# A change to a kernel

A Trainium2 kernel in Tile for eight cores. Each change is traced through the code before it is run; then its result is given, and at the end why.

## The inputs

From the reference program:

~~~python
kernel_name = 'mk_sandwich_d1_jaxref_r8_49f40a'
~~~

The reference program's inputs, by name, type and shape, before any split over the cores:

~~~text
L0_attn_x: bfloat16 [8, 512, 128]
L0_attn_w_qkv: bfloat16 [128, 6144]
L0_attn_w_out: bfloat16 [1024, 128]
L0_ffn_router_W: bfloat16 [128, 15]
L0_ffn_router_b: bfloat16 [15]
L0_ffn_sW1: bfloat16 [128, 128]
L0_ffn_sb1: bfloat16 [128]
L0_ffn_sW2: bfloat16 [128, 128]
L0_ffn_sb2: bfloat16 [128]
L0_ffn_eW1: bfloat16 [15, 128, 128]
L0_ffn_eb1: bfloat16 [15, 128]
L0_ffn_eW2: bfloat16 [15, 128, 128]
L0_ffn_eb2: bfloat16 [15, 128]
~~~

## The kernel

This version passes the check below.

~~~python
from contextlib import ExitStack
import concourse.bass as bass
import concourse.tile as tile
from concourse import mybir
from concourse.masks import make_identity
from concourse.kernels.custom_comms.mesh import tile_mesh_allgather_device
F32 = mybir.dt.float32
BF = mybir.dt.bfloat16
AF = mybir.ActivationFunctionType
ALU = mybir.AluOpType
AX = mybir.AxisListType
GROUPS = [list(range(8))]
ALL8 = ("core_a", "core_b", "hbm")
P = 128
NB = 4
H = 8
E = 15
SCALE = 128 ** -0.5
EPS = 1e-5
BIG = 1e30
def input_shard_spec():
    return {
        "L0_attn_x": (ALL8, None, None),
        "L0_attn_w_out": (ALL8, None),
    }
def kernel(tc, ins, outs):
    with ExitStack() as es:
        _body(tc, ins, outs, es)
def _body(tc, ins, outs, es):
    nc = tc.nc
    out = outs[0]
    x_in = ins["L0_attn_x"]
    wqkv = ins["L0_attn_w_qkv"]
    cst = es.enter_context(tc.tile_pool(name="cst", bufs=1))
    wk = es.enter_context(tc.tile_pool(name="wk", bufs=4))
    st = es.enter_context(tc.tile_pool(name="st", bufs=4))
    ps_s = es.enter_context(tc.tile_pool(name="ps_s", bufs=4, space=bass.MemoryType.PSUM))
    ps_e = es.enter_context(tc.tile_pool(name="ps_e", bufs=2, space=bass.MemoryType.PSUM))
    ps_c = es.enter_context(tc.tile_pool(name="ps_c", bufs=2, space=bass.MemoryType.PSUM))
    def mm_tile(shape, dt=F32, name="c"):
        return ps_c.tile(shape, dt, name=name, tag="c")
    def e_tile(shape, dt=F32, name="e"):
        return ps_e.tile(shape, dt, name=name, tag="e")
    def s_tile(shape, dt=F32, name="s"):
        return ps_s.tile(shape, dt, name=name, tag="s")
    x_sb = cst.tile([P, NB, 128], BF, name="x_sb")
    xv = x_in[0].rearrange("(b p) d -> p b d", p=P)
    nc.sync.dma_start(x_sb[:, 0:2, :], xv[:, 0:2, :])
    nc.scalar.dma_start(x_sb[:, 2:4, :], xv[:, 2:4, :])
    pid = nc.scalar.partition_id()
    wqu = cst.tile([P, 2, H * 128], BF, name="wqu")
    nc.sync.dma_start(wqu[:], wqkv[:, 0:2 * 1024].rearrange("k (t e) -> k t e", t=2))
    wown = cst.tile([P, 3, 128], BF, name="wown")
    nc.scalar.dma_start(
        wown[:],
        wqkv[:, 3072:6144].rearrange("k (t e) -> k t e", t=3)[:, :, bass.ds(pid * 128, 128)],
    )
    wvu = cst.tile([P, H * 128], BF, name="wvu")
    nc.sync.dma_start(wvu[:], wqkv[:, 2 * 1024:3 * 1024])
    wo = cst.tile([P, 128], BF, name="wo")
    nc.sync.dma_start(wo[:], ins["L0_attn_w_out"][:, :])
    b1r = cst.tile([E + 1, 128], BF, name="b1r")
    b2r = cst.tile([E + 1, 128], BF, name="b2r")
    rw = cst.tile([P, E], BF, name="rw")
    rb = cst.tile([1, E], BF, name="rb")
    w1 = cst.tile([P, E + 1, 128], BF, name="w1")
    w2 = cst.tile([P, E + 1, 128], BF, name="w2")
    ident = cst.tile([P, P], BF, name="ident")
    make_identity(nc, ident[:])
    nident = cst.tile([P, P], BF, name="nident")
    nc.gpsimd.tensor_scalar(nident[:], ident[:], -1.0, None, ALU.mult)
    ones = cst.tile([1, P], BF, name="ones")
    nc.vector.memset(ones[:], 1.0)
    mneg = cst.tile([P, NB, 128], BF, name="mneg")
    nc.gpsimd.memset(mneg[:], 0.0)
    nc.gpsimd.affine_select(mneg[:], mneg[:], pattern=[[0, NB], [-1, 128]], compare_op=ALU.is_gt, fill=-BIG, base=0, channel_multiplier=1)
    epst = cst.tile([P, 1], F32, name="epst")
    nc.vector.memset(epst[:], EPS)
    vo = cst.tile([P, NB, H, 130], BF, name="vo")
    nc.gpsimd.memset(vo[:, :, :, 128:130], 1.0)
    tl0 = nc.scalar.preload_act_table_set("natural_log_exp_and_others")
    def ln_scale(src, nb):
        stats = st.tile([P, nb, 6], F32, name="stats")
        mv = st.tile([P, nb, 2], F32, name="mv")
        for b in range(nb):
            nc.vector.bn_stats(stats[:, b, :], src(b))
        for b in range(nb):
            nc.vector.bn_aggr(mv[:, b, :], stats[:, b, :])
        lnv = st.tile([P, nb], F32, name="lnv")
        rstd = st.tile([P, nb], F32, name="rstd")
        nc.scalar.activation(lnv[:], mv[:, :, 1], AF.Ln, bias=epst[:])
        last = nc.scalar.activation(rstd[:], lnv[:], AF.Exp, scale=-0.5)
        return mv, rstd, last
    def ln_apply(dst, src, mv, rstd, nb):
        for b in range(nb):
            nc.vector.tensor_scalar(dst(b), src(b), mv[:, b, 0:1], rstd[:, b:b + 1], ALU.subtract, ALU.mult)
    wuT = cst.tile([P, 2, H * 128], BF, name="wuT")
    au = cst.tile([P, H * 128], BF, name="au")
    for g in range(2):
        gs = slice(g * 512, (g + 1) * 512)
        wuT_ps = s_tile([P, 2, 512], BF, "wuT_ps")
        for t in range(2):
            for k in range(4):
                nc.tensor.transpose(wuT_ps[:, t, k * 128:(k + 1) * 128], wqu[:, t, (g * 4 + k) * 128:(g * 4 + k + 1) * 128], ident[:])
        if g == 0:
            nc.vector.tensor_copy(wuT[:, :, gs], wuT_ps[:])
        else:
            nc.scalar.copy(wuT[:, :, gs], wuT_ps[:])
    xn = cst.tile([P, NB, 128], BF, name="xn")
    mv, rstd, last = ln_scale(lambda b: x_sb[:, b, :], NB)
    ln_apply(lambda b: xn[:, b, :], lambda b: x_sb[:, b, :], mv, rstd, NB)
    with tc.issue_after(last.ins):
        tl1 = nc.scalar.preload_act_table_set("silu_and_others")
    xnT_ps = mm_tile([P, 512], BF, "xnT_ps")
    for b in range(NB):
        nc.tensor.transpose(xnT_ps[:, b * 128:(b + 1) * 128], xn[:, b, :], ident[:])
    xnT = cst.tile([P, 512], BF, name="xnT")
    nc.vector.tensor_copy(xnT[:], xnT_ps[:])
    def make_au(g):
        gs = slice(g * 512, (g + 1) * 512)
        f = mm_tile([P, 512], F32, "f")
        for k in range(4):
            hs = slice((g * 4 + k) * 128, (g * 4 + k + 1) * 128)
            nc.tensor.matmul(f[:, k * 128:(k + 1) * 128], wuT[:, 0, hs], wuT[:, 1, hs], start=True, stop=True)
        with tc.issue_after(tl1.ins):
            nc.scalar.activation(au[:, gs], f[:], AF.Copy, scale=SCALE)
    make_au(0)
    wT_ps = mm_tile([P, 3, 128], BF, "wT_ps")
    for k in range(3):
        nc.tensor.transpose(wT_ps[:, k, :], wown[:, k, :], ident[:])
    wT = cst.tile([P, 3, 128], BF, name="wT")
    nc.vector.tensor_copy(wT[:], wT_ps[:])
    f_ps = mm_tile([P, 2, 128], F32, "f_ps")
    nc.tensor.matmul(f_ps[:, 0, :], wT[:, 0, :], wT[:, 1, :], start=True, stop=True)
    nc.tensor.matmul(f_ps[:, 1, :], wT[:, 2, :], wo[:], start=True, stop=True)
    mine = cst.tile([P, 2 * 128], BF, name="mine")
    nc.vector.tensor_scalar(mine[:, :128], f_ps[:, 0, :], SCALE, None, ALU.mult)
    nc.vector.tensor_copy(mine[:, 128:], f_ps[:, 1, :])
    every = cst.tile([P, H, 2 * 128], BF, name="every")
    tile_mesh_allgather_device(tc, every[:], mine[:], "R p f -> S p R f", replica_groups=GROUPS)
    make_au(1)
    def behind(t):
        nc.gpsimd.tensor_copy(t, every[0:1, 0, 0:1])
    behind(w1[0:1, 0, 0:1])
    behind(w2[0:1, 0, 0:1])
    behind(b1r[0:1, 0:1])
    nc.sync.dma_start(b1r[:E, :], ins["L0_ffn_eb1"][:, :])
    nc.sync.dma_start(b1r[E:E + 1, :], ins["L0_ffn_sb1"][None, :])
    nc.sync.dma_start(w1[:, :E, :], ins["L0_ffn_eW1"][:, :, :].rearrange("e d h -> d e h"))
    nc.sync.dma_start(w1[:, E, :], ins["L0_ffn_sW1"][:, :])
    nc.sync.dma_start(rw[:], ins["L0_ffn_router_W"][:, :])
    nc.sync.dma_start(rb[:], ins["L0_ffn_router_b"][None, :])
    nc.sync.dma_start(b2r[:E, :], ins["L0_ffn_eb2"][:, :])
    nc.sync.dma_start(b2r[E:E + 1, :], ins["L0_ffn_sb2"][None, :])
    nc.sync.dma_start(w2[:, :E, :], ins["L0_ffn_eW2"][:, :, :].rearrange("e d h -> d e h"))
    nc.sync.dma_start(w2[:, E, :], ins["L0_ffn_sW2"][:, :])
    vu = cst.tile([P, NB, H * 128], BF, name="vu")
    quT = cst.tile([P, H, 512], BF, name="quT")
    qT = cst.tile([P, H, 512], BF, name="qT")
    silT = cst.tile([P, H, 512], BF, name="silT")
    def copy_on(eng, dst, src):
        if eng == "act":
            with tc.issue_after(tl1.ins):
                nc.scalar.copy(dst, src)
        else:
            nc.vector.tensor_copy(dst, src)
    def proj(dst, w, h, eng, tile):
        m = tile([P, 512])
        nc.tensor.matmul(m[:], w, xnT[:], start=True, stop=True)
        copy_on(eng, dst[:, h, :], m[:])
    def qu_of(hp):
        for h in (2 * hp, 2 * hp + 1):
            proj(quT, au[:, h * 128:(h + 1) * 128], h, "dve", e_tile)
    def q_of(hp):
        for h in (2 * hp, 2 * hp + 1):
            proj(qT, every[:, h, 0:128], h, "dve", e_tile)
    def vu_of(hp, eng):
        hs = slice(hp * 256, hp * 256 + 256)
        for c in range(2):
            m = e_tile([P, 2, 256])
            for b in range(2):
                nc.tensor.matmul(m[:, b, :], xnT[:, (2 * c + b) * 128:(2 * c + b + 1) * 128], wvu[:, hs], start=True, stop=True)
            copy_on(eng, vu[:, 2 * c:2 * c + 2, hs], m[:])
    def v_of(b, eng):
        for g in range(2):
            m = mm_tile([P, 4, 128])
            nc.tensor.matmul(m[:], xnT[:, b * 128:(b + 1) * 128], every[:, g * 4:(g + 1) * 4, 128:256], start=True, stop=True)
            copy_on(eng, vo[:, b, g * 4:(g + 1) * 4, 0:128], m[:])
    def z_of(h):
        z = s_tile([P, 512])
        nc.tensor.matmul(z[:], ident[:], mneg[:], start=True, stop=False)
        for b in range(NB):
            sl = slice(b * 128, (b + 1) * 128)
            nc.tensor.matmul(z[:, sl], xnT[:, sl], quT[:, h, sl], start=False, stop=b == NB - 1)
        la = wk.tile([P, 512], BF, name="la")
        with tc.issue_after(tl1.ins):
            nc.scalar.activation(la[:], z[:], AF.Tanh, scale=0.5)
        la2 = wk.tile([P, 512], BF, name="la2")
        nc.vector.tensor_scalar(la2[:], la[:], 1.0, None, ALU.add)
        return la2
    def su_of(h, la3):
        su = s_tile([P, 512])
        for b in range(NB):
            sl = slice(b * 128, (b + 1) * 128)
            nc.tensor.matmul(su[:, sl], vu[:, b, h * 128:(h + 1) * 128], la3[:, sl], start=True, stop=True)
        sil = wk.tile([P, 512], BF, name="sil")
        with tc.issue_after(tl1.ins):
            last_silu = nc.scalar.activation(sil[:], su[:], AF.Silu, scale=0.5)
        nc.gpsimd.affine_select(silT[:, h, :], sil[:], pattern=[[0, NB], [1, 128]], compare_op=ALU.is_ge, fill=BIG, base=0, channel_multiplier=-1)
        return last_silu
    la = [None] * H
    qu_of(0)
    la[0] = z_of(0)
    vu_of(0, "act")
    la[1] = z_of(1)
    qu_of(1)
    for hp in range(4):
        h0 = 2 * hp
        if hp < 3:
            la[h0 + 2] = z_of(h0 + 2)
            vu_of(hp + 1, "act" if hp < 1 else "dve")
        su_of(h0, la[h0])
        if hp < 3:
            la[h0 + 3] = z_of(h0 + 3)
        if hp < 2:
            qu_of(hp + 2)
        last_silu = su_of(h0 + 1, la[h0 + 1])
    for hp in range(4):
        q_of(hp)
        v_of(hp, "act")
    with tc.issue_after(last_silu.ins):
        tl2 = nc.scalar.preload_act_table_set("natural_log_exp_and_others")
    es.enter_context(tc.issue_after(tl2.ins))
    def sil_sub(dst, h, b):
        nc.tensor.matmul(dst, nident[:], silT[:, h, b * 128:(b + 1) * 128], start=False, stop=True)
    NH = [4, 2, 1, 1]
    pT = [cst.tile([P, H // NH[i], i + 1, NH[i], 128], BF, name=f"pT{i}") for i in range(NB)]
    def scores(i):
        n = NH[i]
        for g in range(H // n):
            s = s_tile([P, i + 1, n, 128], name="s")
            hs = slice(g * n, g * n + n)
            for j in range(i + 1):
                nc.tensor.matmul(s[:, j, :, :], xnT[:, j * 128:(j + 1) * 128], qT[:, hs, i * 128:(i + 1) * 128], start=True, stop=j < i)
            nc.tensor.matmul(s[:, i, :, :], nident[:], silT[:, hs, i * 128:(i + 1) * 128], start=False, stop=True)
            nc.scalar.activation(pT[i][:, g, :, :, :], s[:], AF.Exp)
    HG = [[0, 1, 2], [3, 4, 5], [6, 7]]
    tmpP = cst.tile([P, H, NB, 128], BF, name="tmpP")
    rdall = cst.tile([P, NB, H], F32, name="rdall")
    def pv(i):
        for heads in HG:
            n = len(heads)
            o = e_tile([P, 3, 129])
            for k, h in enumerate(heads):
                for j in range(i + 1):
                    nc.tensor.matmul(o[:, k, :], pT[i][:, h // NH[i], j, h % NH[i], :], vo[:, j, h, 0:129], start=j == 0, stop=j == i)
            rd = rdall[:, i, heads[0]:heads[0] + n].unsqueeze(2)
            nc.vector.reciprocal(rd, o[:, :n, 128:129])
            nc.vector.tensor_tensor(tmpP[:, heads[0]:heads[0] + n, i, :], o[:, :n, 0:128], rd.to_broadcast([P, n, 128]), ALU.mult)
    x1 = cst.tile([P, NB, 128], F32, name="x1")
    fin = cst.tile([P, NB, 128], BF, name="fin")
    xtT = cst.tile([P, NB * 128], BF, name="xtT")
    cw = cst.tile([P, NB, E + 1], F32, name="cw")
    nc.gpsimd.memset(cw[:], 1.0)
    cwT = cst.tile([E + 1, NB * 128], BF, name="cwT")
    t3 = cst.tile([P, NB, 8], F32, name="t3")
    nc.gpsimd.memset(t3[:], 3.0e38)
    def residual_norm(src, base, dst, nb, eng):
        stats = st.tile([P, 2, 6], F32, name="stats_r")
        mv = st.tile([P, 2, 2], F32, name="mv_r")
        for b in range(nb):
            nc.vector.bn_stats(stats[:, b, :], src(b))
        for b in range(nb):
            nc.vector.bn_aggr(mv[:, b, :], stats[:, b, :])
        lnv = st.tile([P, 2], F32, name="lnv_r")
        rstd = st.tile([P, 2], F32, name="rstd_r")
        nc.scalar.activation(lnv[:, :nb], mv[:, :nb, 1], AF.Ln, bias=epst[:])
        nc.scalar.activation(rstd[:, :nb], lnv[:, :nb], AF.Exp, scale=-0.5)
        u = st.tile([P, 2, 128], F32, name="u")
        for b in range(nb):
            nc.vector.tensor_scalar(u[:, b, :], src(b), mv[:, b, 0:1], None, ALU.subtract)
        for b in range(nb):
            nc.vector.scalar_tensor_tensor(dst(b), u[:, b, :], rstd[:, b:b + 1], base(b), ALU.mult, ALU.add)
    def chain(b0, nb, eng):
        bank = mm_tile([P, 512], F32, "bank")
        acc = bank[:, 0:nb * 128]
        xtT_ps = bank[:, 256:256 + nb * 64].bitcast(BF)
        cwT_ps = bank[:E + 1, 384:384 + nb * 64].bitcast(BF)
        lg = bank[:, 0:nb * 16].rearrange("p (b e) -> p b e", b=nb)[:, :, 0:E]
        ts = slice(b0 * 128, (b0 + nb) * 128)
        for h in range(H):
            nc.tensor.matmul(acc, ident[:], tmpP[:, h, b0:b0 + nb, :].rearrange("p a b -> p (a b)"), start=h == 0, stop=h == H - 1)
        residual_norm(lambda b: acc[:, b * 128:(b + 1) * 128], lambda b: x_sb[:, b0 + b, :], lambda b: x1[:, b0 + b, :], nb, eng)
        xt = st.tile([P, 2, 128], BF, name="xt")
        mv, rstd, _ = ln_scale(lambda b: x1[:, b0 + b, :], nb)
        for b in range(nb):
            eng.tensor_scalar(xt[:, b, :], x1[:, b0 + b, :], mv[:, b, 0:1], rstd[:, b:b + 1], ALU.subtract, ALU.mult)
        for b in range(nb):
            nc.tensor.transpose(xtT_ps[:, b * 128:(b + 1) * 128], xt[:, b, :], ident[:])
        nc.scalar.copy(xtT[:, ts], xtT_ps)
        for b in range(nb):
            nc.tensor.matmul(lg[:, b, :], xtT[:, (b0 + b) * 128:(b0 + b + 1) * 128], rw[:], start=True, stop=False)
            nc.tensor.matmul(lg[:, b, :], ones[:], rb[:], start=False, stop=True)
        top = st.tile([P, 2, 8], F32, name="top")
        rest = st.tile([P, 2, E], F32, name="rest")
        nmx = st.tile([P, 2], F32, name="nmx")
        ex = st.tile([P, 2, E], F32, name="ex")
        den = st.tile([P, 2], F32, name="den")
        rd = st.tile([P, 2], F32, name="rd2")
        sel = st.tile([P, 2, E], F32, name="sel")
        for b in range(nb):
            nc.vector.max(top[:, b, :], lg[:, b, :])
        nc.vector.tensor_scalar(nmx[:, :nb], top[:, :nb, 0], -1.0, None, ALU.mult)
        for b in range(nb):
            nc.scalar.activation(ex[:, b, :], lg[:, b, :], AF.Exp, bias=nmx[:, b:b + 1], accum_out=den[:, b:b + 1])
        nc.gpsimd.tensor_copy(t3[:, b0:b0 + nb, 0:3], top[:, :nb, 0:3])
        for b in range(nb):
            nc.vector.match_replace(rest[:, b, :], t3[:, b0 + b, :], lg[:, b, :], 3.0e38)
        nc.vector.reciprocal(rd[:, :nb], den[:, :nb])
        nc.vector.scalar_tensor_tensor(sel[:, :nb, :], rest[:, :nb, :], 3.0e38, ex[:, :nb, :], ALU.is_ge, ALU.mult)
        nc.vector.tensor_tensor(cw[:, b0:b0 + nb, 0:E], sel[:, :nb, :], rd[:, :nb].unsqueeze(2).to_broadcast([P, nb, E]), ALU.mult)
        cwb = st.tile([P, 2, E + 1], BF, name="cwb")
        nc.gpsimd.tensor_copy(cwb[:, :nb, :], cw[:, b0:b0 + nb, :])
        for b in range(nb):
            nc.tensor.transpose(cwT_ps[:, b * 128:(b + 1) * 128], cwb[:, b, :], ident[:])
        nc.scalar.copy(cwT[:, ts], cwT_ps)
    half = cst.tile([E + 1, 1], F32, name="half")
    nc.gpsimd.memset(half[:], 1.0)
    nc.gpsimd.affine_select(half[:], half[:], pattern=[[0, 1]], compare_op=ALU.is_ge, fill=0.0, base=7, channel_multiplier=-1)
    nb1 = cst.tile([P, E + 1], F32, name="nb1")
    b1c = cst.tile([P, E + 1], F32, name="b1c")
    b2x = cst.tile([E + 1, 128], BF, name="b2x")
    def biases():
        t = mm_tile([P, E + 1], BF, "b1T_ps")
        nc.tensor.transpose(t[:], b1r[:], ident[:E + 1, :E + 1])
        b1T = cst.tile([P, E + 1], BF, name="b1T")
        nc.vector.tensor_copy(b1T[:], t[:])
        nc.vector.tensor_copy(b1c[:], t[:])
        nc.vector.tensor_scalar(nb1[:], t[:], -1.0, None, ALU.mult)
        w = mm_tile([P, E + 1], F32, "bw_ps")
        for e in range(E + 1):
            nc.tensor.matmul(w[:, e:e + 1], w2[:, e, :], b1T[:, e:e + 1], start=True, stop=True)
        bw = cst.tile([P, E + 1], BF, name="bw")
        nc.vector.tensor_copy(bw[:], w[:])
        t2 = mm_tile([E + 1, P], BF, "bwT_ps")
        nc.tensor.transpose(t2[:], bw[:], ident[:])
        nc.vector.scalar_tensor_tensor(b2x[:], t2[:], half[:], b2r[:], ALU.mult, ALU.add)
    hT = cst.tile([P, E + 1, NB * 128], BF, name="hT")
    hS = cst.tile([P, E + 1, 3 * 128], BF, name="hS")
    cwB = {nb: cst.tile([P, E + 1, nb * 128], BF, name=f"cwB{nb}") for nb in (1, 2)}
    cwD = {nb: nc.dram_tensor(f"cwD{nb}", [E + 1, nb * 128], BF) for nb in (1, 2)}
    def spread(b0, nb):
        nc.sync.dma_start(cwD[nb][:, :], cwT[:, b0 * 128:(b0 + nb) * 128])
        nc.sync.dma_start(cwB[nb][:].rearrange("p e t -> p (e t)"), cwD[nb][:, :].rearrange("e t -> (e t)").partition_broadcast(P))
    def scaled(b0, nb):
        ts = slice(b0 * 128, (b0 + nb) * 128)
        for e0 in range(0, E + 1, 4):
            nc.vector.tensor_tensor(hS[:, e0:e0 + 4, ts], hT[:, e0:e0 + 4, ts], cwB[nb][:, e0:e0 + 4, :], ALU.mult)
    def finish_scaled(b0, nb, eng):
        y = mm_tile([P, nb, 128], F32, "y")
        for b in range(nb):
            t = slice((b0 + b) * 128, (b0 + b + 1) * 128)
            nc.tensor.matmul(y[:, b, :], cwT[:, t], b2r[:], start=True, stop=False)
            for e in range(E + 1):
                nc.tensor.matmul(y[:, b, :], hS[:, e, t], w2[:, e, :], start=False, stop=e == E)
        residual_norm(lambda b: y[:, b, :], lambda b: x1[:, b0 + b, :], lambda b: fin[:, b0 + b, :], nb, eng)
    ytmp = cst.tile([P, E + 1, NB, 128], BF, name="ytmp")
    def hidden(b0, nb, eng):
        bs = slice(b0 * 128, (b0 + nb) * 128)
        w = nb * 128
        per = 512 // w
        for g in range((E + 1) // per):
            m = s_tile([P, per, w])
            e0 = g * per
            for i in range(per):
                nc.tensor.matmul(m[:, i, :], w1[:, e0 + i, :], xtT[:, bs], start=True, stop=True)
            if eng == "a" or (eng == "m" and g >= 2):
                for i in range(per):
                    nc.scalar.activation(hT[:, e0 + i, bs], m[:, i, :], AF.Relu, bias=b1c[:, e0 + i:e0 + i + 1])
            else:
                nc.vector.tensor_tensor(hT[:, e0:e0 + per, bs], m[:], nb1[:, e0:e0 + per].unsqueeze(2).to_broadcast([P, per, w]), ALU.max)
    def combine(b, engs):
        for g in range(4):
            m = s_tile([P, 4, 128])
            for i in range(4):
                e = g * 4 + i
                nc.tensor.matmul(m[:, i, :], hT[:, e, b * 128:(b + 1) * 128], w2[:, e, :], start=True, stop=True)
            if engs[g] == "a":
                for i in range(4):
                    e = g * 4 + i
                    nc.scalar.activation(ytmp[:, e, b, :], m[:, i, :], AF.Copy, scale=cw[:, b, e:e + 1])
            else:
                nc.vector.tensor_tensor(ytmp[:, g * 4:g * 4 + 4, b, :], m[:], cw[:, b, g * 4:g * 4 + 4].unsqueeze(2).to_broadcast([P, 4, 128]), ALU.mult)
    def finish(b0, nb, b2, eng):
        bs = slice(b0, b0 + nb)
        y = mm_tile([P, nb, 128], F32, "y")
        for e in range(E + 1):
            nc.tensor.matmul(y[:], ident[:], ytmp[:, e, bs, :], start=e == 0, stop=False)
        for b in range(nb):
            nc.tensor.matmul(y[:, b, :], cwT[:, (b0 + b) * 128:(b0 + b + 1) * 128], b2[:], start=False, stop=b == nb - 1)
        residual_norm(lambda b: y[:, b, :], lambda b: x1[:, b0 + b, :], lambda b: fin[:, b0 + b, :], nb, eng)
    gats = {}
    def gather(b0, nb):
        if (b0, nb) not in gats:
            gats[b0, nb] = nc.dram_tensor(f"gat{b0}_{nb}", [8, nb * 128, 128], BF)
        gat = gats[b0, nb]
        src = fin[:, b0:b0 + nb, :]
        dst = gat[:, :, :].rearrange("r (b p) d -> p r b d", p=P)
        tile_mesh_allgather_device(tc, dst, src, "R p b d -> S p R b d", replica_groups=GROUPS)
        nc.sync.dma_start(out[:, b0 * 128:(b0 + nb) * 128, :].rearrange("r t d -> r (t d)"), gat[:, :, :].rearrange("r t d -> r (t d)"))
    def attention_with_max():
        for i in range(NB):
            w = (i + 1) * 128
            bs = slice(i * 128, w)
            for h in range(H):
                s = s_tile([P, 512], F32, "s")
                nc.tensor.matmul(s[:, :w], qT[:, h, bs], xnT[:, :w], start=True, stop=False)
                nc.tensor.matmul(s[:, bs], silT[:, h, bs], nident[:], start=False, stop=True)
                mx = st.tile([P, 1], F32, name="mx")
                nc.vector.reduce_max(mx[:], s[:, :w], axis=AX.X)
                nmx = st.tile([P, 1], F32, name="nmx_s")
                nc.vector.tensor_scalar(nmx[:], mx[:], -1.0, None, ALU.mult)
                pe = wk.tile([P, 512], BF, name="pe")
                nc.scalar.activation(pe[:, :w], s[:, :w], AF.Exp, bias=nmx[:])
                pe_ps = mm_tile([P, 512], BF, "pe_ps")
                for j in range(i + 1):
                    nc.tensor.transpose(pe_ps[:, j * 128:(j + 1) * 128], pe[:, j * 128:(j + 1) * 128], ident[:])
                peT = wk.tile([P, 512], BF, name="peT")
                nc.vector.tensor_copy(peT[:, :w], pe_ps[:, :w])
                o = e_tile([P, 129])
                for j in range(i + 1):
                    nc.tensor.matmul(o[:], peT[:, j * 128:(j + 1) * 128], vo[:, j, h, 0:129], start=j == 0, stop=j == i)
                rd = st.tile([P, 1], F32, name="rd_s")
                nc.vector.reciprocal(rd[:], o[:, 128:129])
                nc.vector.tensor_scalar(tmpP[:, h, i, :], o[:, 0:128], rd[:], None, ALU.mult)
    def unsafe():
        low = st.tile([P, NB * H], F32, name="low")
        okc = cst.tile([P, 1], F32, name="okc")
        flat = rdall[:].rearrange("p a b -> p (a b)")
        nc.vector.tensor_scalar(low[:], flat, 1.0e-30, None, ALU.is_ge)
        good = st.tile([P, NB * H], F32, name="good")
        nc.vector.scalar_tensor_tensor(good[:], flat, 1.0e20, low[:], ALU.is_le, ALU.mult)
        nc.vector.reduce_sum(okc[:], good[:], axis=AX.X)
        okb = cst.tile([P, 2], BF, name="okb")
        nc.vector.tensor_copy(okb[:], okc[:].to_broadcast([P, 2]))
        oks = cst.tile([P, 8, 2], BF, name="oks")
        tile_mesh_allgather_device(tc, oks[:], okb[:], "R p f -> S p R f", replica_groups=GROUPS)
        return oks
    def read_flag(oks):
        tot = e_tile([1, 16], F32, "tot")
        nc.tensor.matmul(tot[:], onec[:], oks[:].rearrange("p a b -> p (a b)"), start=True, stop=True)
        least = st.tile([1, 1], F32, name="least")
        nc.vector.tensor_reduce(least[:], tot[:], axis=AX.X, op=ALU.min)
        flag = cst.tile([1, 1], mybir.dt.int32, name="flag")
        nc.vector.tensor_scalar(flag[:], least[:], NB * H * 128 - 0.5, None, ALU.is_lt)
        return nc.values_load(flag[0:1, 0:1], min_val=0, max_val=1)
    onec = cst.tile([P, 1], BF, name="onec")
    nc.gpsimd.memset(onec[:], 1.0)
    scores(0)
    pv(0)
    scores(1)
    pv(1)
    biases()
    chain(0, 2, nc.vector)
    spread(0, 2)
    scores(2)
    pv(2)
    chain(2, 1, nc.vector)
    spread(2, 1)
    scores(3)
    pv(3)
    chain(3, 1, nc.vector)
    oks = unsafe()
    hidden(0, 2, "a")
    scaled(0, 2)
    finish_scaled(0, 2, nc.vector)
    gather(0, 2)
    hidden(2, 1, "a")
    scaled(2, 1)
    finish_scaled(2, 1, nc.vector)
    gather(2, 1)
    flag = read_flag(oks)
    hidden(3, 1, "m")
    combine(3, "vavv")
    finish(3, 1, b2x, nc.vector)
    gather(3, 1)
    with tc.If(flag != 0, preferred_fallthrough_block=False, name="fallback"):
        attention_with_max()
        for b0 in (0, 2):
            chain(b0, 2, nc.vector)
            hidden(b0, 2, "a")
            combine(b0, "vvvv")
            combine(b0 + 1, "vvvv")
            finish(b0, 2, b2r, nc.vector)
            gather(b0, 2)
~~~

## The check

Each version is built for the chip and then run in the instruction-level simulator with its race detector on. The run must end, and the outputs must be finite and agree with the reference within bounds. A version can fail by a data race, a semaphore race, a deadlock, NaN or inf, wrong values, a read of memory that it has not written, or a refusal by the build. The simulator fills memory that was never written with NaN and refuses most reads of bytes that still belong to an earlier tile. Tile gives a tile its slot at its first write; tiles of one tag take their slots in the order in which the code first writes them, while other ready work may be reordered; a deadlock over slots is found when the kernel is built.

## Change 1, to the kernel above

~~~diff
--- before.py
+++ after.py
@@ -364,7 +364,7 @@
             for e in range(E + 1):
                 nc.tensor.matmul(y[:, b, :], hS[:, e, t], w2[:, e, :], start=False, stop=e == E)
         residual_norm(lambda b: y[:, b, :], lambda b: x1[:, b0 + b, :], lambda b: fin[:, b0 + b, :], nb, eng)
-    ytmp = cst.tile([P, E + 1, NB, 128], BF, name="ytmp")
+    ytmp = cst.tile([P, E + 1, 128], BF, name="ytmp")
     def hidden(b0, nb, eng):
         bs = slice(b0 * 128, (b0 + nb) * 128)
         w = nb * 128
@@ -388,26 +388,25 @@
             if engs[g] == "a":
                 for i in range(4):
                     e = g * 4 + i
-                    nc.scalar.activation(ytmp[:, e, b, :], m[:, i, :], AF.Copy, scale=cw[:, b, e:e + 1])
+                    nc.scalar.activation(ytmp[:, e, :], m[:, i, :], AF.Copy, scale=cw[:, b, e:e + 1])
             else:
-                nc.vector.tensor_tensor(ytmp[:, g * 4:g * 4 + 4, b, :], m[:], cw[:, b, g * 4:g * 4 + 4].unsqueeze(2).to_broadcast([P, 4, 128]), ALU.mult)
-    def finish(b0, nb, b2, eng):
-        bs = slice(b0, b0 + nb)
+                nc.vector.tensor_tensor(ytmp[:, g * 4:g * 4 + 4, :], m[:], cw[:, b, g * 4:g * 4 + 4].unsqueeze(2).to_broadcast([P, 4, 128]), ALU.mult)
+    def finish(b0, b2, eng):
+        nb = 1
         y = mm_tile([P, nb, 128], F32, "y")
         for e in range(E + 1):
-            nc.tensor.matmul(y[:], ident[:], ytmp[:, e, bs, :], start=e == 0, stop=False)
+            nc.tensor.matmul(y[:], ident[:], ytmp[:, e:e + 1, :], start=e == 0, stop=False)
         for b in range(nb):
             nc.tensor.matmul(y[:, b, :], cwT[:, (b0 + b) * 128:(b0 + b + 1) * 128], b2[:], start=False, stop=b == nb - 1)
         residual_norm(lambda b: y[:, b, :], lambda b: x1[:, b0 + b, :], lambda b: fin[:, b0 + b, :], nb, eng)
-    gats = {}
+    gats = [cst.tile([P, 8, 128], BF, name=f"gat{b}") for b in range(NB)]
     def gather(b0, nb):
-        if (b0, nb) not in gats:
-            gats[b0, nb] = nc.dram_tensor(f"gat{b0}_{nb}", [8, nb * 128, 128], BF)
-        gat = gats[b0, nb]
-        src = fin[:, b0:b0 + nb, :]
-        dst = gat[:, :, :].rearrange("r (b p) d -> p r b d", p=P)
-        tile_mesh_allgather_device(tc, dst, src, "R p b d -> S p R b d", replica_groups=GROUPS)
-        nc.sync.dma_start(out[:, b0 * 128:(b0 + nb) * 128, :].rearrange("r t d -> r (t d)"), gat[:, :, :].rearrange("r t d -> r (t d)"))
+        for b in range(b0, b0 + nb):
+            gat = gats[b]
+            tile_mesh_allgather_device(tc, gat[:], fin[:, b, :], "R (a q) d -> S (R a) q d", sizes={"q": 8}, replica_groups=GROUPS)
+            nc.sync.dma_start(
+                out[:, b * 128:(b + 1) * 128, :].rearrange("r (a q) d -> r a (q d)", q=8),
+                gat[:].rearrange("(r a) q d -> r a (q d)", r=8))
     def attention_with_max():
         for i in range(NB):
             w = (i + 1) * 128
@@ -482,14 +481,14 @@
     flag = read_flag(oks)
     hidden(3, 1, "m")
     combine(3, "vavv")
-    finish(3, 1, b2x, nc.vector)
+    finish(3, b2x, nc.vector)
     gather(3, 1)
     with tc.If(flag != 0, preferred_fallthrough_block=False, name="fallback"):
         attention_with_max()
         for b0 in (0, 2):
             chain(b0, 2, nc.vector)
             hidden(b0, 2, "a")
-            combine(b0, "vvvv")
-            combine(b0 + 1, "vvvv")
-            finish(b0, 2, b2r, nc.vector)
+            for b in (b0, b0 + 1):
+                combine(b, "vvvv")
+                finish(b, b2r, nc.vector)
             gather(b0, 2)
~~~

### Trace

1. The hunks in order.
 - Hunk 1: `ytmp` goes from `[P, E + 1, NB, 128]` to `[P, E + 1, 128]`, in pool `cst`.
 - Hunk 2a: `combine` writes `ytmp[:, e, :]` or `ytmp[:, g * 4:g * 4 + 4, :]`, with no block index.
 - Hunk 2b: `finish(b0, b2, eng)` fixes `nb = 1` and reads `ytmp[:, e:e + 1, :]` into `y`, tag `c`.
 - Hunk 2c: `gats` becomes four SBUF tiles `[P, 8, 128]` BF instead of DRAM tensors.
 - Hunk 2d: `gather` loops over blocks with the pattern `"R (a q) d -> S (R a) q d"`, q = 8, and one output DMA per block.
 - Hunk 3: the call sites lose `nb`, and the fallback alternates `combine` and `finish` per block.

2. Space. Old `ytmp` takes 16 * 4 * 128 * 2 = 16384 bytes per partition and the new one 4096. The four `gats` take 4 * 8 * 128 * 2 = 8192. The net change is 16384 - 4096 - 8192 = 4096 bytes less. In `finish`, `y` is at most 512 bytes in one bank, still tag `c`. No space refusal arises.

3. `combine(3, "vavv")`. For g = 0, `m` is `[P, 4, 128]`, the output `ytmp[:, 0:4, :]` is `[P, 4, 128]`, and `cw[:, 3, 0:4]` is broadcast to `[P, 4, 128]`: equal shapes. For g = 1 on ScalarE, e runs 4..7, each writing `ytmp[:, e, :]`, `[P, 128]`, from `m[:, i, :]`. For g = 3, e runs 12..15, the last row of E + 1 = 16. All 16 rows are written before `finish` reads them.

4. `finish(3, b2x, nc.vector)`. `y` is `[P, 1, 128]` and `ytmp[:, e:e + 1, :]` is `[P, 1, 128]`. e = 0 has `start=True` and covers all of `y`; e = 1..15 accumulate. The bias matmul uses `cwT[:, 384:512]`, 16 partitions, with `b2x` `[16, 128]`, and `stop` at b = 0. The zero region in the Trainium skill's "PSUM" page is the whole bank, but only this group is in this bank. The sum is the same as before.

5. Do blocks overwrite each other in the shared `ytmp`? In the main path only block 3 uses it. In the fallback the order is `combine(0)`, `finish(0)`, `combine(1)`, `finish(1)`, then 2 and 3. A write by `combine(1)` follows reads by `finish(0)` of the same tile, and Tile orders that write after read. Had the fallback kept both combines ahead of finish, block 0 would be lost; `for b in (b0, b0 + 1):` with both calls inside closes this.

6. PSUM slots in the fallback. `finish` takes tag `c` twice per pair instead of once, with two slots. Each `y` is read only by its own `residual_norm`, and no later `c` tile is needed for that. `chain` has released its `bank` by then, after its final `cwT` copy. No cycle forms. The `st` tiles `stats_r`, `mv_r`, `lnv_r`, `rstd_r` and `u` have 4 slots each, with values consumed inside the call.

7. Arguments. `finish` is called with three arguments in both places: `finish(3, b2x, nc.vector)` and `finish(b, b2r, nc.vector)`. `fin[:, b0 + b, :]` inside has b = 0 only. The lambda's own b hides the outer one.

8. Gather geometry. The source `fin[:, b, :]` is `[128, 128]`, partition p = a * 8 + q, with a in 0..15. The destination on every receiver is partition R * 16 + a, then q, d. For R = 0, a = 0, source partitions 0..7 go to partition 0, q = 0..7. For R = 3, a = 5, q = 2, partition 42 goes to partition 53, row 2. For R = 7, a = 15, q = 7, partition 127 goes to partition 127, row 7. The product is 8 * 16 = 128 partitions, so every byte of `gat` is written exactly once and no two ranks overlap.

9. Does the source view split the partition? Ordered (a q) is partitions 0..127 in plain order, so the source can be one step of one row with count 128 and the destination 16 partitions of 1024 elements; both have 16384 elements in the same order. The helper's body and its handling of `sizes` are left out. Nothing printed contradicts it.

10. Output DMA. `out[:, b*128:(b+1)*128, :]` as `"r (a q) d -> r a (q d)"` is `[8, 16, 1024]`, with r stepping 65536 elements and a stepping 1024. The source `"(r a) q d -> r a (q d)"` is `[8, 16, 1024]`, partition 16r + a. Element (3, 5, 2*128 + d) is token 5*8 + 2 = 42 of rank 3, which matches step 8. For b = 3 the rows are 384..511, the last of 512. The values by index are right.

11. Is that SBUF view legal for a DMA? As written its dim 0 steps 16 partitions and dim 1 steps one. The Trainium skill's "DMA: Bandwidth & Descriptors" warns that a later dim stepping whole partitions builds and mis-addresses on the chip, since the partition comes from dim 0 only. Here, unlike the `(k p) f -> p k f` case, 16 * 1 row equals the step of r, so the two dims are contiguous and fold into a single 128-partition dim with the same order. The DRAM side would then keep its own three dims. Whether the builder folds them, or the simulator walks the flat form, is not printed. Either gives the values of step 10; only an unfolded dim-0 reading would give wrong values. This stays the open risk.

12. Coverage. Main calls: `gather(0, 2)` handles blocks 0 and 1, `gather(2, 1)` block 2, `gather(3, 1)` block 3. All 512 rows of each rank are written. `fin` rows 0 and 1 come from `finish_scaled(0, 2)`, row 2 from `finish_scaled(2, 1)` and row 3 from `finish`. All precede their gather in the code, and Tile tracks the read of `fin`.

13. Reuse across the fallback. If taken, `gather(0, 2)` writes `gats[0]` and `gats[1]` again while a peer might still read them for its output DMA. Each core's own output DMA reads its local tile, a Tile-tracked read on a tile the collective writes. The old code likewise reused `gats[0, 2]` under the same helper, but the newly reused tiles are 2 and 3. The helper's ready signals to peers, issued on the receiver's dependencies, are what would order them; the helper is not printed. `flag` is zero when every `rdall` lies between 1e-30 and 1e20, so in ordinary data this block is skipped.

14. Semaphores and queues. On the main path there are four output gathers instead of three and one more output DMA on the SP queue, all with Tile-made semaphores. The output DMA reads `gat` after the collective writes it, through the same tile. No transposing DMA exists near the remote writes. Each partition's row is 256 bytes in and 2 KiB out, far below 65,535 descriptors per engine.

15. Weighing. The arithmetic of `combine` and `finish`, slot order, space and row coverage all close. The riskiest new access is the source of the output DMA, `gat[:].rearrange("(r a) q d -> r a (q d)", r=8)`; its steps fold into one contiguous partition dim, and the indices agree with the gather's `(R a) q d`. The remaining doubt is wrong values or a refusal if that view is taken unfolded. The forecast is a pass.

Verdict before the run: it passes the check (chance of passing: 77 in 100).

### Result

The version read memory that it had not written, or went out of bounds.

~~~text
concourse.bass_interp.WorkerFailure: Worker process crashed during simulation: 2 (exit code 1), 3 (exit code 1), 4 (exit code 1), 5 (exit code 1), 6 (exit code 1), 7 (exit code 1)
Worker 2 raised ValueError: gat0_538: access pattern [[16384, 8], [1, 16384]] at element offset 0, with 2-byte elements, spans bytes [0, 32768) of each partition, counted from the tensor's first byte there, but the tensor's bytes there are [0, 2048). On trn2 a run past the end does not wrap into the next partition: it lands on whatever is allocated after the tensor in the same one. Keep the access inside the tensor, or allocate one tensor that covers the whole range
(The other workers' errors are in this exception's `raised`, and on stderr.)
~~~

## Trying a fix

Step 11 names this view. In the message for gat0_538, [16384, 8] is r, stepping 16 partitions of 1024 elements; a and (q d) merge into [1, 16384], 32768 bytes against the 2048 held. A repair needs the true partition in dim 0: one copy per rank, with matching DRAM shapes.

~~~diff
--- before.py
+++ after.py
@@ -405,7 +405,8 @@
             gat = gats[b]
             tile_mesh_allgather_device(tc, gat[:], fin[:, b, :], "R (a q) d -> S (R a) q d", sizes={"q": 8}, replica_groups=GROUPS)
-            nc.sync.dma_start(
-                out[:, b * 128:(b + 1) * 128, :].rearrange("r (a q) d -> r a (q d)", q=8),
-                gat[:].rearrange("(r a) q d -> r a (q d)", r=8))
+            for r in range(8):
+                nc.sync.dma_start(
+                    out[r, b * 128:(b + 1) * 128, :].rearrange("(a q) d -> a q d", q=8),
+                    gat[r * 16:(r + 1) * 16, :, :])
     def attention_with_max():
         for i in range(NB):
~~~

Each source is 16 partitions of 1024 elements, so every access stays within the 2048 bytes of its partition, and both sides are [16, 8, 128]. Partition 53, row 2 still reaches token 42 of rank 3. The copies rise to 8 per block with no new space. The remaining risk is the gather's own split (a q) of the source partitions inside a helper that is not printed; it could hide wrong values. Chance of passing: 83 in 100.

The patched version passed the check.

The run confirms that the eight rank copies carry the right values and stay inside each partition's row; it was not run on a chip. The patch cures the fault: partitions now stand in dim 0 of each source. It gives up the single output DMA per block, 32 in place of 4 on the main path. One copy per rank is one repair, not the only one: a gather that puts the token's row in the partition and the rank in the free dimension would let one copy per block keep the partition in dim 0. The forecast's worry over the gather's split rested on left-out lines. No printed line gives the value of `flag`. If it was zero, as step 13 expects for ordinary data, the fallback's copies went untested.

## Why change 1 failed

The deciding rule is in the Trainium skill's "DMA: Bandwidth & Descriptors": the partition comes from dim 0 alone, and later dims run on inside that partition. Before the change `gat` was a DRAM tensor, which has no partitions, so splitting its leading dims was harmless.

A chip would be harmed too: that page records such DMAs as running and reading whatever is allocated after the tensor, as measured on trn2. This kernel was not run on a chip.

The trace in hindsight. Step 11 went wrong. It quoted the right warning, then set it aside with "the two dims are contiguous and fold into a single 128-partition dim" and "Either gives the values of step 10". That fold was assumed.

The numbers of step 10 were enough to show the merge that the message prints. a steps 1024 and `(q d)` counts 1024, so a and `(q d)` can fold on both sides. Even with no merge, `r a (q d)` has a as a non-leading dim stepping one whole partition, which is the warned form.

Step 15 repeated the fold and based its forecast on it. Step 10 checked flat indices only, which does not establish what a DMA reads. Its index map was sound: the patched version keeps it and passes.

To carry over. When a DMA staging buffer moves from DRAM to SBUF, write each SBUF view as [step, count] pairs and check that only dim 0 steps partitions and that the later dims, merged or not, stay within one partition's row. A flat index match, as with `(r a) q d -> r a (q d)`, does not show this.
